# A change to a kernel

A Trainium2 kernel in raw Bass. Each change is traced through the code before it is run; then its result is given, and at the end why.

## The inputs

From the reference program:

~~~python
kernel_name = 'mk_xattn_ffn_d2_seqx_r4_1ad2f1'
~~~

The reference program's inputs, by name, type and shape:

~~~text
x: float32 [32, 256, 256]
ctx_768: float32 [32, 77, 192]
L0_xattn_Wq: float32 [256, 1024]
L0_xattn_Wk: float32 [192, 1024]
L0_xattn_Wv: float32 [192, 1024]
L0_xattn_Wo: float32 [1024, 256]
L0_xattn_bo: float32 [256]
L0_ffn_w_gate: int32 [768, 256]
L0_ffn_w_up: int32 [768, 256]
L0_ffn_w_down: int32 [256, 768]
L1_xattn_Wq: float32 [256, 1024]
L1_xattn_Wk: float32 [192, 1024]
L1_xattn_Wv: float32 [192, 1024]
L1_xattn_Wo: float32 [1024, 256]
L1_xattn_bo: float32 [256]
L1_ffn_rhs: float32 [256, 256]
~~~

## The kernel

This version passes the check below. Parts that the changes do not touch are left out, as marked.

~~~python
from contextlib import ExitStack
import numpy as np
import concourse.bass as bass
from concourse import mybir
ALU = mybir.AluOpType
ACT = mybir.ActivationFunctionType
# ... lines 7 to 12 stand in the diff
HEADS, DH = 16, 64
UNITS = 4
HPU = HEADS // UNITS
PPU = HPU // 2
EPS = 1e-5
INT8_MAX = 127.0
MAGIC = 1.5 * 2.0 ** 23
def xattn_ffn_kernel(nc, x, ctx, wq0, wk0, wv0, wo0, bo0, w_gate, w_up, w_down,
                     wq1, wk1, wv1, wo1, bo1, rhs, out):
    B, NQ, D = x.shape
    NK, DC = ctx.shape[1], ctx.shape[2]
    INNER = HEADS * DH
    HID = w_gate.shape[0]
    QT = NQ // P
    KT = D // P
    MT = INNER // P
# ... lines 29 to 33 left out
    HG = HB * NK
    GRP = 2 * HG
# ... lines 36 to 38 left out
    SUBV = [(t * P, min(P, GRP - t * P)) for t in range(VR)]
# ... lines 40 to 42 left out
    W_UP = 64.0
    Q_DOWN, O_DOWN = DH ** -0.5 / W_UP, 1.0 / W_UP
    H_UP = 0.5
    HID_SCALE = 0.5 * H_UP / INT8_MAX ** 2
    FFN_SCALE = 1.0 / (H_UP * INT8_MAX)
    stack = ExitStack()
    with stack:
        def sb(name, shape, dt, where=stack):
            return where.enter_context(nc.sbuf_tensor(name, shape, dt))
        def sem(name):
            return stack.enter_context(nc.semaphore(name))
        keys_d = [nc.dram_tensor(f"keys_{l}", (P, B, 2, 2, HALF, NK), F16).ap() for l in range(2)]
        vals_d = [nc.dram_tensor(f"vals_{l}", (2, TOK, INNER), F16).ap() for l in range(2)]
        mid_d = nc.dram_tensor("mid_x", (B, NQ, D), F32).ap()
        nrm_d = nc.dram_tensor("mid_n", (B, NQ, D), F32).ap()
        ident = sb("ident", [P, P], F32)
        ident16 = sb("ident16", [P, P], F16)
        half_neg = sb("half_neg", [P, QT], F32)
        eps = sb("eps", [P, QT], F32)
        wq_h = [sb(f"wq_h{l}", [P, KT, INNER], F16) for l in range(2)]
# ... lines 63 to 69 stand in the diff
        rhs_q = sb("rhs_q", [P, KT, D], F16)
        rhs_sb = sb("rhs_sb", [P, D], F32)
        x_pair = sb("x_pair", [P, 2, QT * D], F32)
        x_in, xn = (x_pair[:, i, :].rearrange("p (t d) -> p t d", d=D) for i in range(2))
        st1 = sb("st1", [P, QT, 6], F32)
        mv1 = sb("mv1", [P, QT, 2], F32)
        ve1 = sb("ve1", [P, QT], F32)
        rs1 = sb("rs1", [P, QT], F32)
        psum = stack.enter_context(nc.psum_tensor("psum", [P, 8, 512], F32))
        x16 = sb("x16", [P, QT, 2, D], F16)
        xT = [sb(f"xT{i}", [P, QT, 2, KT, P], F16) for i in range(2)]
        kb = [sb(f"kb{g}", [P, 2, 2, HALF, NK], F16) for g in range(2)]
        qT_h = [sb(f"qT_h{i}", [P, PPU, NQ], F16) for i in range(2)]
        qT_l = [sb(f"qT_l{i}", [P, PPU, NQ], F16) for i in range(2)]
        p16 = [sb(f"p16_{i}", [P, QT, 2, HPU, P], F16) for i in range(2)]
        nmr = [sb(f"nmr{i}", [P, QT], F32) for i in (1, 2, 3)]
# ... lines 86 to 88 left out
        OA = psum[:, 5, :].rearrange("p (t d) -> p t d", d=D)
# ... lines 90 to 114 left out
        c0h, c0l, c1 = ([ct[i][:, k, :] for i in range(2)] for k in range(3))
        c1t = sb("c1t", [P, HG], F16, early)
        qo_land = sb("qo_land", [P, 2, INNER], F32, early)
        int_land = sb("int_land", [P, 6, HID], I32, early)
        rhs_raw = sb("rhs_raw", [P, KT * D], F32, early)
        ks = [sb(f"ks{i}", [P, HB, 2, 2, HALF, NK], F16, early) for i in range(2)]
        s_z = sem("s_z")
        s_k = [sem(f"s_k{j}") for j in range(8)]
        s_kh = sem("s_kh")
        s_kl = sem("s_kl")
        s_kp = sem("s_kp")
        s_ri = [sem(f"s_ri{i}") for i in range(6)]
        s_rr = sem("s_rr")
        s_ro = [sem(f"s_ro{i}") for i in range(8)]
        s_int = sem("s_int")
# ... lines 130 to 135 stand in the diff
        s_st, s_mv, s_ve, s_rs, s_xn = (sem(f"s_{a}") for a in ("st", "mv", "ve", "rs", "xn"))
        kv_items = []
        for l, (wk, wv) in enumerate(((wk0, wv0), (wk1, wv1))):
            for k, w in ((0, wk), (2, wv)):
                kv_items.append(([(w[0:P, :], 0, P)], kf_h[k][l][:, :], kf_l[k][l][:, :], P))
                kv_items.append(([(w[P:DC, :], 0, DCR), (w[P:DC, :], DCR, DCR)],
                                 kf_h[k + 1][l][:, :], kf_l[k + 1][l][:, :], P))
        kv_raw = 2 * [raw[:, 0, :], raw[:, 1, :], raw_f2[:, 0:INNER], x_pair[:, :, :].rearrange("p i c -> p (i c)")]
        qo_items = []
        for l, (wq, wo) in enumerate(((wq0, wo0), (wq1, wo1))):
            for k in range(2):
                qo_items.append((wq[k * P:(k + 1) * P, :], wq_h[l][:, k, :], wq_l[l][:, k, :], W_UP))
                src = wo[k * 4 * P:(k + 1) * 4 * P, :].rearrange("(t p) d -> p t d", p=P)
                qo_items.append((src, wo_h[l][:, 4 * k:4 * k + 4, :].rearrange("p t d -> p (t d)"),
                                 wo_l[l][:, 4 * k:4 * k + 4, :].rearrange("p t d -> p (t d)"), W_UP))
        turned = []
        for w, wT in ((w_gate, wgT), (w_up, wuT)):
            for a in range(2):
                src = w[a * 3 * P:(a + 1) * 3 * P, :].rearrange("(t p) d -> p t d", p=P)
                turned.append((src, [wT[:, k, a * 3 * P:(a + 1) * 3 * P].rearrange("p (t q) -> p t q", q=P)
# ... lines 156 to 172 left out
        HALVES = INNER // 512
# ... lines 174 to 180 left out
        LATE_T = VR - LATE // HALVES
# ... lines 182 to 225 left out
        def load_keys(sp, g, b, l):
            for a in range(2):
                rows = slice(a * DH, (a + 1) * DH)
                sp.dma_start(kb[g][rows, a].rearrange("p r m k -> p (r m k)"),
                             keys_d[l][rows, b, g].rearrange("p r m k -> p (r m k)")).then_inc(s_kb[g], 16)
# ... lines 231 to 238 left out
        def turn(pe, dst, src):
            for k in range(KT):
                for t in range(QT):
                    last = pe.transpose(dst[:, k, t * P:(t + 1) * P], src[:, t, k * P:(k + 1) * P],
                                        (ident if src.dtype == F32 else ident16)[:, :])
            return last
        def product(pe, o, w, x, halved, **flags):
            if not halved:
                return pe.matmul(o, w, x, **flags)
            for b in range(2):
                last = pe.matmul(o[b * DH:(b + 1) * DH], w[:, b * DH:(b + 1) * DH], x, **flags)
            return last
        def queries(pe, u, l, b, o, halved):
            for a in range(PPU):
                w = slice((u * PPU + a) * P, (u * PPU + a + 1) * P)
# ... lines 254 to 256 left out
                for q, (ww, part, k) in enumerate(terms):
                    last = product(pe, oo, ww[:, k, w], xT[home(b)][:, :, part, k, :], halved, start=(q == 0),
                                   stop=(q == len(terms) - 1))
            last.then_inc(s_q, 1)
        def high(act, dst, src, scale=1.0):
            return act.activation(dst, src, ACT.Copy, scale=scale)
        def normalise(act, dst, src, rs, k, s_done):
            for t in range(QT):
                act.activation(dst[:, t, :], src[:, t, :], ACT.Identity, scale=rs[:, t:t + 1],
                               bias=nmr[k][:, t:t + 1]).then_inc(s_done, 1)
# ... lines 267 to 270 left out
        def low(dve, dst, src, hi):
            return dve.tensor_tensor(dst, src, hi, ALU.subtract)
        def low_q(dve, i, src):
            return dve.scalar_tensor_tensor(out=qT_l[i][:, :, :], in0=src, scalar=Q_DOWN, in1=qT_h[i][:, :, :],
                                            op0=ALU.mult, op1=ALU.subtract)
        def normalise_rows(dve, k, dst, src, mv, rs, count, s_done):
            dve.wait_ge(s_inv[k], count)
            dve.sem_inc(s_stgo[k], 1)
            for t in range(QT):
                dve.tensor_scalar(dst[:, t, :], src[:, t, :], mv[:, t, 0:1], rs[:, t:t + 1], ALU.subtract,
                                  ALU.mult).then_inc(s_done, 1)
        def spreads(dve, src, st, s_done):
            for t in range(QT):
                dve.bn_stats(st[:, t, :], src[:, t, :]).then_inc(s_done, 1)
        def moments(dve, k, st, mv, ve, s_spread, s_done, b):
# ... lines 286 to 290 left out
            dve.tensor_scalar(ve[:, :], mv[:, :, 1], EPS, None, ALU.add).then_inc(s_var[k], 1)
# ... lines 292 to 297 left out
        def shift(pool, k, mv, rs, count):
            pool.tensor_scalar(nmr[k][:, :], mv[:, :, 0], -1.0, None, ALU.mult).then_inc(s_neg[k], 1)
            pool.wait_ge(s_inv[k], count)
            pool.wait_ge(s_neg[k], count)
            pool.tensor_tensor(nmr[k][:, :], nmr[k][:, :], rs[:, :], ALU.mult).then_inc(s_nmr[k], 1)
# ... lines 303 to 309 left out
        with nc.Block() as block:
            @block.sync
            def _(sp):
                def load_half(n):
                    for (t0, rows), t in zip(SUB, range(3)):
                        src = ctx_t[n * HG + t0:n * HG + t0 + rows, :]
                        sp.dma_start(cx[n][0:rows, t, 0:DC], src).then_inc(s_cx[n], 16)
                def load_group(g):
                    t1 = (VR - 1) * P
                    src = ctx_t[g * GRP:(g + 1) * GRP, :]
                    sp.dma_start(cg[:, 0:VR - 1, :], src[0:t1, :].rearrange("(t p) c -> p t c", p=P)).then_inc(s_cg, 16)
                    sp.dma_start(cg[0:GRP - t1, VR - 1, :], src[t1:GRP, :]).then_inc(s_cg, 16)
# ... lines 322 to 330 left out
                    for k, dst in enumerate(dsts):
                        sp.dma_start_transpose(dst, w16[j % 4][:, k * n:(k + 1) * n]).then_inc(s_wd[j], 16)
                def load_item(j):
                    for src, p0, n in kv_items[j][0]:
                        sp.dma_start(kv_raw[j][p0:p0 + n, :], src).then_inc(s_k[j], 16)
                load_half(0)
                load_item(0)
                load_item(1)
                load_half(1)
                for j in range(2, 4):
                    load_item(j)
                for j in range(4, 8):
                    sp.wait_ge(s_kl, j - 3)
                    load_item(j)
                    if j == 5:
                        sp.wait_ge(s_ct, 4)
# ... lines 347 to 353 stand in the diff
                    sp.dma_start(keys_d[l][:, b0:b0 + HB].rearrange("p b g r m k -> p (b g r m k)"),
                                 ks[half][:, :, :, :, :, :].rearrange("p b g r m k -> p (b g r m k)")).then_inc(
                                     s_sk[half], 16)
                def store_values(i, l, t):
                    t0, rows = SUBV[t]
                    sp.wait_ge(s_kvf, RING + i * KVT + l * KVL + 2 * MT + (t + 1) * HALVES)
                    for part in range(2):
                        sp.dma_start(vals_d[l][part, i * GRP + t0:i * GRP + t0 + rows, :],
                                     vs[0:rows, part, t, :]).then_inc(s_sv[t], 16)
                for i in range(NG - 1):
                    if 1 <= i:
                        sp.wait_ge(s_cgl, 2 * i)
                        load_group(i + 1)
                    for l in range(2):
                        for half in range(2):
                            store_keys(i, l, half)
# ... lines 370 to 404 left out
            def _(pool):
# ... lines 406 to 411 left out
                for n in range(2):
                    pool.wait_ge(s_cx[n], 48)
                    for rows, ts in ((P, slice(0, 2)), (SUB[2][1], slice(2, 3))):
                        pool.tensor_copy(cx[n][0:rows, ts, DC:2 * P], cx[n][0:rows, ts, P:DC]).then_inc(s_cxd, 1)
                for done, j in ((0, 6), (3, 7)):
                    _, hi, lo, rows = kv_items[j]
                    pool.wait_ge(s_k[j], 16 * len(kv_items[j][0]))
                    pool.tensor_scalar(kv_raw[j], kv_raw[j], W_UP, None, ALU.mult).then_inc(s_kp, 1)
                    pool.wait_ge(s_kp, done + 1)
                    pool.tensor_copy(hi, kv_raw[j]).then_inc(s_kp, 1)
                    pool.wait_ge(s_kp, done + 2)
                    pool.tensor_tensor(lo, kv_raw[j][0:rows, :], hi[0:rows, :], ALU.subtract).then_inc(s_kp, 1)
# ... lines 424 to 427 left out
                def load_ints(j):
                    d, src = int_land[:, j, :], turned[j][0]
                    if len(src.shape) == 3:
                        d = d.rearrange("p (t d) -> p t d", d=D)
                    pool.dma_start(d, src).then_inc(s_ri[j], 16)
                def load_qo(k):
# ... lines 434 to 437 left out
                    d, src = qo_raw[k], qo_items[k][0]
                    if len(src.shape) == 3:
                        d = d.rearrange("p (t d) -> p t d", d=D)
                    pool.dma_start(d, src).then_inc(s_ro[k], 16)
                def paced(j):
                    pool.wait_ge(s_kvf, RING + j)
                load_qo(0)
                load_qo(1)
                paced(KVL + 6)
                load_qo(2)
                load_qo(3)
                for k in range(0, NT, 2):
                    for j in range(k, k + 2):
                        paced(INTS_FROM[j])
                        load_ints(j)
                    if k + 4 < NQO:
                        load_qo(k + 4)
# ... lines 455 to 460 stand in the diff
                pool.tensor_tensor(rs1[:, :], ve1[:, :], half_neg[:, :], ALU.pow).then_inc(s_rs, 1)
                inverse(pool, 0, ve1, rs1, 1)
                shift(pool, 0, mv1, rs1, 1)
            @block.scalar
            def _(act):
                def kv_high(j):
                    act.wait_ge(s_k[j], 16 * len(kv_items[j][0]))
                    act.activation(kv_items[j][1], kv_raw[j], ACT.Copy, scale=W_UP).then_inc(s_kh, 1)
                def split_half(n):
                    at, par = slice(n % 2 * HG, (n % 2 + 1) * HG), n // 2 % 2
                    act.wait_ge(s_ct, 2 * n + 1)
                    act.activation(c0h[par][:, at], psum[:, 0, 0:HG], ACT.Copy).then_inc(s_ch, 1)
                    act.wait_ge(s_ct, 2 * n + 2)
                    after(act, s_cl, 2 * n)
                    act.activation(c1t[DCR:P, :], psum[DCR:P, 1, 0:HG], ACT.Copy).then_inc(s_ch, 1)
# ... lines 476 to 521 left out
            def _(dve):
                def kv_low(j):
                    _, hi, lo, rows = kv_items[j]
                    dve.wait_ge(s_kh, j + 1)
                    dve.scalar_tensor_tensor(out=lo, in0=kv_raw[j][0:rows, :], scalar=W_UP, in1=hi[0:rows, :],
                                             op0=ALU.mult, op1=ALU.subtract).then_inc(s_kl, 1)
                def split_half(n):
                    at, par = slice(n % 2 * HG, (n % 2 + 1) * HG), n // 2 % 2
                    dve.wait_ge(s_ch, 3 * n + 1)
                    dve.tensor_tensor(c0l[par][:, at], psum[:, 0, 0:HG], c0h[par][:, at],
                                      ALU.subtract).then_inc(s_cl, 1)
                    dve.wait_ge(s_ch, 3 * n + 3)
                    dve.tensor_tensor(c1[par][DCR:P, at], psum[DCR:P, 1, 0:HG], c1t[DCR:P, :],
                                      ALU.subtract).then_inc(s_cl, 1)
# ... lines 536 to 541 left out
                def low_tile(i, j, l, kind, a, b):
                    dve.wait_ge(s_kvh, i * KVT + j + 1)
                    dve.scalar_tensor_tensor(out=kv_place(1, kind, a, b), in0=kv_source(j, kind, a), scalar=O_DOWN,
                                             in1=kv_place(0, kind, a, b), op0=ALU.mult,
                                             op1=ALU.subtract).then_inc(s_kvf, 1)
# ... lines 547 to 564 left out
                def qo_low(k):
                    _, hi, lo, scale = qo_items[k]
                    dve.wait_ge(s_wh, k + 1)
                    dve.scalar_tensor_tensor(out=lo, in0=qo_raw[k], scalar=scale,
                                             in1=hi, op0=ALU.mult, op1=ALU.subtract).then_inc(s_wl, 1)
                def scales_of_rhs():
                    dve.wait_ge(s_rt, 1)
                    rt = psum[:, 0, :].rearrange("p (t d) -> p t d", d=D)
                    dve.tensor_reduce(r_amax[:, :], rt, AX_X, ALU.max, apply_absolute_value=True).then_inc(s_rq, 1)
                    dve.wait_ge(s_rq, 1)
                    dve.tensor_scalar(r_scale[:, :], r_amax[:, :], 1e-12, 1.0 / INT8_MAX, ALU.max,
                                      ALU.mult).then_inc(s_rq, 1)
# ... lines 577 to 580 left out
                    for t in range(KT):
                        dve.tensor_scalar(r_q[:, t, :], rt[:, t, :], r_inv[:, t:t + 1], INT8_MAX, ALU.mult,
                                          ALU.min).then_inc(s_rq, 1)
                def round_rhs():
                    dve.wait_ge(s_rq, 5)
                    dve.tensor_scalar(r_q2, r_q, -INT8_MAX, MAGIC, ALU.max, ALU.add).then_inc(s_rq, 1)
                    dve.wait_ge(s_rq, 6)
                    dve.tensor_scalar(r_q, r_q2, MAGIC, None, ALU.subtract).then_inc(s_rq, 1)
                def spread_scale(t):
# ... lines 590 to 593 left out
                    dve.tensor_scalar(r_sp, ident[:, :], 0.0, r_scale[:, t:t + 1], ALU.mult, ALU.add).then_inc(s_rq, 1)
                def place_rhs():
                    dve.wait_ge(s_rt, 2)
                    dve.tensor_copy(rhs_q[:, :, :], psum[:, 1, :].rearrange("p (t d) -> p t d", d=D)).then_inc(s_rq, 1)
                for i in range(NG):
                    for j, tile in enumerate(in_first_part(i)):
# ... lines 600 to 619 left out
                        if (i, j) == (3, 2):
                            dve.wait_ge(s_rt, 4)
                            dve.tensor_copy(rhs_sb[:, :], psum[:, 0, 0:D]).then_inc(s_rq, 1)
# ... lines 623 to 628 left out
                        if (i, j) == (3, 18):
                            dve.wait_ge(s_rs, 1)
                            for t in range(QT):
                                dve.tensor_scalar(xn[:, t, :], x_in[:, t, :], mv1[:, t, 0:1], rs1[:, t:t + 1],
                                                  ALU.subtract, ALU.mult).then_inc(s_xn, 1)
# ... lines 634 to 647 left out
            def _(pe):
                def turn_half(n):
# ... lines 650 to 652 left out
                    for k in range(2):
                        for (t0, rows), t in zip(SUB, range(3)):
                            last = pe.transpose(psum[:, k, t0:t0 + rows], cx[n % 2][0:rows, t, k * P:(k + 1) * P],
                                                ident[0:rows, 0:rows])
# ... lines 657 to 673 left out
                def tile_product(i, j, l, kind, a, b):
# ... lines 675 to 687 left out
                    if kind == "k":
                        w, ts = slice(a * P, (a + 1) * P), slice(b * HG, (b + 1) * HG)
# ... lines 690 to 692 left out
                    else:
                        w = slice(b * 512, (b + 1) * 512)
                        ts = slice(SUBV[a][0], SUBV[a][0] + SUBV[a][1])
# ... lines 696 to 701 left out
                def turn_rhs():
                    pe.wait_ge(s_rr, 16)
                    pe.wait_ge(s_cl, 4)
                    for t in range(KT):
                        for k in range(KT):
                            last = pe.transpose(psum[:, 0, t * D + k * P:t * D + (k + 1) * P],
                                                rhs_raw[:, k * D + t * P:k * D + (t + 1) * P], ident[:, :])
                    last.then_inc(s_rt, 1)
                def turn_back():
                    pe.wait_ge(s_rq, 7)
                    for k in range(KT):
                        for t in range(KT):
                            last = pe.transpose(psum[:, 1, k * D + t * P:k * D + (t + 1) * P],
# ... lines 715 to 747 left out
        x_res = sb("x_res", [P, QT, D], F32)
# ... lines 749 to 757 left out
        x1 = sb("x1", [P, QT, D], F32)
# ... lines 759 to 762 left out
        yn = sb("yn", [P, QT, D], F32)
        x2 = sb("x2", [P, QT, D], F32)
        x216 = sb("x216", [P, QT, 2, D], F16)
        x2T = sb("x2T", [P, QT, 2, KT, P], F16)
        th = sb("th", [P, 2, NQ], F32)
        sg = sb("sg", [P, 2, NQ], F32)
        hf = sb("hf", [P, 2, NQ], F32)
        hT_h = sb("hT_h", [P, HC, NQ], F16)
        hT_l = sb("hT_l", [P, HC, NQ], F16)
        am = sb("am", [P, QT, 2], F32)
        am_n, step_n = sb("am_n", [P, QT], F32), sb("step_n", [P, QT], F32)
        lsc = sb("lsc", [P, QT], F32)
        linv = sb("linv", [P, QT], F32)
        q_a = sb("q_a", [P, QT, D], F32)
        q_i = sb("q_i", [P, QT, D], F16)
        qiT = sb("qiT", [P, KT, NQ], F16)
        ya = sb("ya", [P, QT, D], F32)
# ... lines 780 to 786 stand in the diff
        s_s, s_m, s_e, s_r = sem("s_s"), sem("s_m"), sem("s_e"), sem("s_r")
        s_p, s_ph, s_pl = sem("s_p"), sem("s_ph"), sem("s_pl")
        s_pt = [sem(f"s_pt{i}") for i in range(UNITS)]
        s_pv, s_oh, s_ol, s_oa = sem("s_pv"), sem("s_oh"), sem("s_ol"), sem("s_oa")
        s_st2, s_mv2, s_x2 = sem("s_st2"), sem("s_mv2"), sem("s_x2")
        s_st3, s_mv3, s_yn = sem("s_st3"), sem("s_mv3"), sem("s_yn")
        s_x216h, s_x216l, s_x2d = sem("s_x216h"), sem("s_x216l"), sem("s_x2d")
        s_g, s_th, s_sg, s_hf, s_hh = sem("s_g"), sem("s_th"), sem("s_sg"), sem("s_hf"), sem("s_hh")
        s_hlp, s_hld = sem("s_hlp"), sem("s_hld")
        s_d, s_yx, s_yd = sem("s_d"), sem("s_yx"), sem("s_yd")
        s_y, s_ys = sem("s_y"), sem("s_ys")
        s_am, s_ls, s_li, s_qa, s_qi = sem("s_am"), sem("s_ls"), sem("s_li"), sem("s_qa"), sem("s_qi")
        s_qt, s_qe, s_a1, s_ya, s_ysum, s_yo = (sem(f"s_{a}") for a in ("qt", "qe", "a1", "ya", "ysum", "yo"))
        mid_rows = mid_d.rearrange("b (t p) d -> b p t d", p=P)
        out_rows = out.rearrange("b (t p) d -> b p t d", p=P)
        n_rows = nrm_d.rearrange("b (t p) d -> b p t d", p=P)
# ... lines 803 to 877 left out
        def bodies(eng, body, steps=(2, 2)):
            done = 0
            for (first, last), step in zip(LOOPS, steps):
                for h in range(done, first):
# ... lines 882 to 885 left out
                done = last
            for h in range(done, NB + 2):
                body(h, h, *kinds[h])
        with nc.Block() as block:
            @block.sync
            def _(sp):
                def load_values(g, at, l):
                    src = vals_d[l].rearrange("r k c -> k r c")[bass.ds(at, NK), :,
                                                               g * 2 * HPU * DH:(g + 1) * 2 * HPU * DH]
                    sp.dma_start(vb[g][:, :, :], src).then_inc(s_vb[g], 16)
                def store_late_values(t):
                    t0, rows = SUBV[t]
                    sp.wait_ge(s_kvf, RING + LATE_BASE + (t - LATE_T + 1) * HALVES)
                    for part in range(2):
                        sp.dma_start(vals_d[1][part, (NG - 1) * GRP + t0:(NG - 1) * GRP + t0 + rows, :],
                                     vs[0:rows, part, t, :]).then_inc(s_sv[t], 16)
# ... lines 902 to 922 left out
                sp.wait_ge(s_bo, 32)
                def body(h, like, lay, plan):
# ... lines 925 to 938 left out
                    for u in range(UNITS):
                        turning = lay[(u - 1) // UNITS] is not None
                        if u == 0 and lay[-1] is not None:
                            after(sp, s_x1, h - 1)
                            if lay[-1] == 1:
                                sp.wait_ge(s_y, 16 * (h - 1 - B + 2))
                            sp.dma_start(x_res[:, :, :], batch_of(x_src[lay[-1]], b_res)).then_inc(s_xr, 16)
# ... lines 946 to 992 left out
            def _(pe):
                def scores(k, u, k_need):
# ... lines 995 to 1000 left out
                    for t in range(QT):
                        for a in range(PPU):
                            at = slice((t * PPU + a) * NK, (t * PPU + a + 1) * NK)
                            for q, (w, part) in enumerate(terms):
                                done = (t, a, q) == (QT - 1, PPU - 1, len(terms) - 1)
                                for b in range(2):
                                    rows = slice(b * DH, (b + 1) * DH)
                                    last = pe.matmul(SC[:, b, at], w[rows, a, t * P:(t + 1) * P],
                                                     kb[u // 2][rows, b, part, u % 2 * PPU + a, :],
                                                     start=(q == 0), stop=(q == len(terms) - 1))
                                    if done:
                                        last.then_inc(s_s, 1)
                def project(k, u, l):
                    pe.wait_ge(s_ol, k + 1)
                    for t in range(QT):
                        for a in range(PPU):
                            ts, m = slice(t * P, (t + 1) * P), u * PPU + a
                            for q, (oo, ww) in enumerate(((oT_h[u % 2], wo_h[l]), (oT_l[u % 2], wo_h[l]),
                                                          (oT_h[u % 2], wo_l[l]))):
                                first = u == 0 and t == 0 and a == 0 and q == 0
# ... lines 1021 to 1026 stand in the diff
                    pe.wait_ge(s_vb[u // 2], v_need)
                    if o is OV:
                        after(pe, s_ol, k)
                    else:
                        pe.wait_ge(s_e, QT * UNITS * NB)
                    pe.wait_ge(s_pt[u], p_need)
                    for a in range(PPU):
                        for q, (part, pp) in enumerate(((0, 0), (0, 1), (1, 0))):
                            for b in range(2):
                                hd = 2 * a + b
                                c = (u % 2 * HPU + hd) * DH
                                at = pp * HPU + a
                                last = pe.matmul(o[b * DH:(b + 1) * DH, a, :].rearrange("p (t q) -> p t q", q=P),
                                                 vb[u // 2][:, part, c:c + DH],
                                                 pT[u][0:NK, b, at:at + PPU + 1:PPU, :], start=(q == 0), stop=(q == 2))
                    last.then_inc(s_pv, 1)
                def gate_up(c, o):
                    for a, w in ((0, wgT), (1, wuT)):
                        oo = o[:, a, :].rearrange("p (t q) -> p t q", q=P)
                        terms = [(k, part) for k in range(KT) for part in range(2)]
                        for q, (k, part) in enumerate(terms):
                            last = product(pe, oo, w[:, k, c * P:(c + 1) * P], x2T[:, :, part, k, :], True,
                                           start=(q == 0), stop=(q == len(terms) - 1))
                    last.then_inc(s_g, 1)
                def down(t, o):
                    terms = [(c, hh) for c in range(HC) for hh in (hT_h, hT_l)]
                    for q, (c, hh) in enumerate(terms):
                        last = product(pe, o[:, 0, :], hh[:, c, t * P:(t + 1) * P], wdT[:, c, :], True, start=(q == 0),
                                       stop=(q == len(terms) - 1))
                    last.then_inc(s_d, 1)
                def quantised(t, o):
                    for k in range(KT):
                        last = product(pe, o[:, 0, :], qiT[:, k, t * P:(t + 1) * P], rhs_q[:, k, :], True,
                                       start=(k == 0), stop=(k == KT - 1))
                    last.then_inc(s_a1, 1)
                def late_values(e):
                    if e >= 2:
                        pe.wait_ge(s_kvf, RING + LATE_BASE + e - 1)
                    t0, rows = SUBV[LATE_T + e // HALVES]
                    w = slice(e % HALVES * 512, (e % HALVES + 1) * 512)
                    h0, l0, h1 = (ct1[:, k, t0:t0 + rows] for k in range(3))
# ... lines 1068 to 1072 left out
                def body(h, like, lay, plan):
# ... lines 1074 to 1079 left out
                    for u in range(UNITS):
# ... lines 1081 to 1111 left out
                        if four is not None:
                            if u == 0:
                                after(pe, s_x1, h - 1)
# ... lines 1115 to 1117 left out
                            if like == 2:
                                pe.wait_ge(s_kvf, RING + LATE_BASE + LATE - 1)
                            gate_up(0, bank("gu", 0))
                        if u == 2 and lay[-3] == 0:
                            down(1, bank("down", 1))
                        if u == 2 and lay[-2] == 0:
                            if like == 2:
                                pe.wait_ge(s_kvf, RING + LATE_BASE + LATE)
                            gate_up(1, bank("gu", 1))
                        if u == 2 and lay[-2] == 1:
                            pe.wait_ge(s_qi, h - 1 - B)
                            turn(pe, as_f16(bank("turned_q", 0)), q_i).then_inc(s_qt, 1)
                        if three is not None and (like, u) != (NB, 2):
                            weigh_values(n + u - 3, (u - 3) % UNITS, 16 * (h + (u - 3) // UNITS + 1),
                                         32 * (h + (u - 3) // UNITS + 1), OV)
                        if (like, u) in LATE_AT:
# ... lines 1134 to 1139 stand in the diff
                def body(h, like, lay, plan):
                    n = UNITS * h
                    def bank(*use):
                        return RG[plan[use][0]]
                    def tanh_gate(c, b):
                        k = HC * b + c
                        act.wait_ge(s_g, k + 1)
                        after(act, s_sg, k - 1)
                        act.activation(th[:, c % 2, :], bank("gu", c)[:, 0, :], ACT.Tanh,
                                       scale=G_SCALE).then_inc(s_th, 1)
                    def high_hidden(c, b):
                        act.wait_ge(s_hf, HC * b + c + 1)
                        if c == 0:
                            after(act, s_d, QT * b)
                        high(act, hT_h[:, c, :], hf[:, c % 2, :]).then_inc(s_hh, 1)
# ... lines 1155 to 1159 left out
                    def exponentials(k, i, t):
                        act.wait_ge(s_m, QT * k + t + 1)
                        after(act, s_p, QT * (k - 2) + t + 1)
                        for b in range(HPU):
                            last = act.activation(ex[i][:, t, b, :], SC[:, t, b * NK:(b + 1) * NK], ACT.Exp,
                                                  bias=nmax[i][:, t, b:b + 1], accum_out=den[i][:, t, b:b + 1])
                        last.then_inc(s_e, 1)
                    for u in range(UNITS):
# ... lines 1168 to 1197 left out
                        if u == 2 and lay[-2] == 1 and like <= NB:
                            act.wait_ge(s_li, h - 1 - B)
                            after(act, s_qi, h - 2 - B)
                            for t in range(QT):
                                act.activation(q_a[:, t, :], x2[:, t, :], ACT.Copy, scale=linv[:, t:t + 1],
                                               bias=MAGIC).then_inc(s_qa, 1)
# ... lines 1204 to 1239 left out
            def _(dve):
                def body(h, like, lay, plan):
# ... lines 1242 to 1244 left out
                    def sigmoid_gate(c, b):
                        dve.wait_ge(s_th, HC * b + c + 1)
                        dve.scalar_tensor_tensor(out=sg[:, c % 2, :], in0=th[:, c % 2, :], scalar=1.0,
                                                 in1=bank("gu", c)[:, 0, :], op0=ALU.add,
                                                 op1=ALU.mult).then_inc(s_sg, 1)
                    def hidden(c, b):
# ... lines 1251 to 1256 left out
                        dve.scalar_tensor_tensor(out=hf[:, c % 2, :], in0=o[:, 1, :], scalar=HID_SCALE,
                                                 in1=sg[:, c % 2, :], op0=ALU.mult, op1=ALU.mult).then_inc(s_hf, 1)
# ... lines 1259 to 1261 left out
                    def out_rows(t):
                        dve.wait_ge(s_d, QT * (h - 3) + t + 1)
                        dve.wait_ge(s_yx, h - 2)
                        dve.scalar_tensor_tensor(out=y[:, t, :], in0=bank("down", t)[:, 0, :], scalar=FFN_SCALE,
                                                 in1=y[:, t, :], op0=ALU.mult, op1=ALU.add).then_inc(s_yd, 1)
                    def quantising_scale(g):
                        dve.wait_ge(s_am, g + 1)
                        dve.tensor_scalar(lsc[:, :], am_n[:, :] if like == NB + 1 else am[:, :, 0], 1e-12, 1.0 / INT8_MAX, ALU.max,
                                          ALU.mult).then_inc(s_ls, 1)
# ... lines 1271 to 1279 left out
                    for u in range(UNITS):
                        if u == 0 and lay[-2] == 0:
                            dve.wait_ge(s_x1, h - 1)
# ... lines 1283 to 1296 left out
                        if u == 2 and lay[-2] == 1:
                            dve.wait_ge(s_qa, QT * (h - 1 - B))
                            after(dve, s_qt, h - 2 - B)
                            dve.tensor_scalar(q_i[:, :, :], q_a[:, :, :], MAGIC + INT8_MAX, MAGIC,
                                              ALU.min, ALU.subtract).then_inc(s_qi, 1)
# ... lines 1302 to 1305 left out
                        if late_tile(like, u) is not None:
                            e = late_tile(like, u)
                            dve.wait_ge(s_kvh, LATE_BASE + e + 1)
                            dve.scalar_tensor_tensor(out=late_place(1, e), in0=late_bank(e), scalar=O_DOWN,
                                                     in1=late_place(0, e), op0=ALU.mult,
                                                     op1=ALU.subtract).then_inc(s_kvf, 1)
# ... lines 1312 to 1325 left out
                        if u == 0 and lay[-2] == 1:
                            dve.wait_ge(s_x1, h - 1)
                            spreads(dve, x1, st2, s_st2)
                            moments(dve, 1, st2, mv2, ve2, s_st2, s_mv2, h - 2)
                        if u == 0 and like == NB + 1:
                            for t in range(QT):
                                dve.tensor_scalar(x2[:, t, :], x1[:, t, :], mv2[:, t, 0:1], None,
                                                  ALU.subtract).then_inc(s_x2, 1)
# ... lines 1334 to 1338 left out
                            dve.tensor_tensor(am_n[:, :], am[:, :, 0], rs2[:, :], ALU.mult).then_inc(s_am, 1)
                            quantising_scale(h - 2 - B)
                            dve.wait_ge(s_li, h - 1 - B)
                            dve.tensor_tensor(step_n[:, :], linv[:, :], rs2[:, :], ALU.mult).then_inc(s_end, 1)
                            dve.wait_ge(s_end, 2)
                            for t in range(QT):
                                dve.tensor_scalar(q_a[:, t, :], x2[:, t, :], step_n[:, t:t + 1], MAGIC, ALU.mult,
                                                  ALU.add).then_inc(s_qa, 1)
# ... lines 1347 to 1358 left out
                            sigmoid_gate(5, h - 3)
                        if u == 1 and lay[-3] == 0:
                            hidden(5, h - 3)
                        if u == 3 and lay[-2] == 1:
                            for t in range(QT):
                                dve.wait_ge(s_a1, QT * (h - 2 - B) + t + 1)
                                dve.scalar_tensor_tensor(out=ya[:, t, :], in0=bank("quant", t)[:, 0, :],
                                                         scalar=lsc[:, t:t + 1], in1=rhs_sb[:, :], op0=ALU.mult,
                                                         op1=ALU.mult).then_inc(s_ya, 1)
                        if u == 1 and lay[1] == 1:
                            dve.wait_ge(s_xh, h + 3 - B)
                            low(dve, turned_rows(like + 1, 1),
                                bank("turned_x", 0).rearrange("p k (t q) -> p t k q", q=P),
                                turned_rows(like + 1, 0)).then_inc(s_xl, 1)
                        if u == 1 and lay[-2] == 1 and like <= NB:
                            dve.wait_ge(s_x2, QT * (h - 1))
# ... lines 1375 to 1384 stand in the diff
                            dve.tensor_scalar(qiT[:, :, :], as_f16(bank("turned_q", 0)), -INT8_MAX, None,
                                              ALU.max).then_inc(s_qe, 1)
                        if u == 2 and lay[-3] == 0:
                            out_rows(1)
                        if u == 0 and lay[-3] == 0:
                            hidden(4, h - 3)
                        if u == 3 and lay[-2] == 0:
                            sigmoid_gate(2, h - 2)
                            hidden(2, h - 2)
                            sigmoid_gate(3, h - 2)
                            hidden(3, h - 2)
                        if lay[0] is not None and not (u == 2 and lay[-2] == 0):
                            reciprocals(n + u, u % 2, 0)
                        if u == 0 and lay[-2] == 0:
                            normalise_rows(dve, 1, x2, x1, mv2, rs2, h - 1, s_x2)
                        if u == 3 and lay[-2] == 1:
                            dve.wait_ge(s_ya, QT * (h - 1 - B))
                            after(dve, s_yo, 16 * (h - 2 - B))
                            dve.tensor_tensor(yo[:, :, :], ya[:, :, :], x1[:, :, :], ALU.add).then_inc(s_ysum, 1)
                        if u == 2 and lay[-3] == 0:
                            dve.wait_ge(s_yd, QT * (h - 2))
                            spreads(dve, y, st3, s_st3)
                        if u == 2 and lay[-2] == 0:
                            sigmoid_gate(1, h - 2)
                        if u == 2 and lay[-2] == 0:
# ... lines 1410 to 1416 stand in the diff
                            if lay[-1] == 0 or like == B + 1:
                                after(dve, s_yx, h - 1)
                            dve.scalar_tensor_tensor(out=x1[:, :, :], in0=OA, scalar=O_DOWN, in1=x_res[:, :, :],
                                                     op0=ALU.mult, op1=ALU.add).then_inc(s_x1, 1)
                bodies(dve, body, (1, 2))
            @block.gpsimd
            def _(pool):
                def body(h, like, lay, plan):
                    def low_hidden(c, b):
                        pool.wait_ge(s_hh, HC * b + c + 1)
                        pool.tensor_tensor(hT_l[:, c, :], hf[:, c % 2, :], hT_h[:, c, :],
                                           ALU.subtract).then_inc(s_hlp, 1)
                    def weights_of(b, v, t):
                        k = UNITS * b + v
                        i = v % 2
                        pool.wait_ge(s_r, QT * k + t + 1)
                        after(pool, s_pl, QT * (k - 1) + t + 1)
                        r = rden[i][:, t, :].unsqueeze(2).to_broadcast([P, HPU, NK])
                        pool.tensor_tensor(pr[:, t, :, :], ex[i][:, t, :, :], r, ALU.mult).then_inc(s_p, 1)
                    def low_of(b, v, t):
                        d = p16[v % 2]
                        pool.wait_ge(s_ph, QT * (UNITS * b + v) + t + 1)
                        pool.tensor_tensor(d[:, t, 1, :, 0:NK], pr[:, t, :, :], d[:, t, 0, :, 0:NK],
                                           ALU.subtract).then_inc(s_pl, 1)
                    def probabilities(b, v, t, between=None):
                        k = UNITS * b + v
                        weights_of(b, v, t)
                        pool.wait_ge(s_p, QT * k + t + 1)
                        after(pool, s_pt[(v - 2) % UNITS], 32 * (b + v // 2))
                        pool.tensor_copy(p16[v % 2][:, t, 0, :, 0:NK], pr[:, t, :, :]).then_inc(s_ph, 1)
                        if between is not None:
                            low_hidden(*between)
                        low_of(b, v, t)
# ... lines 1450 to 1459 stand in the diff
                            weights_of(h - 1, 3, 1)
                            low_of(h - 1, 3, 0)
                            low_of(h - 1, 3, 1)
                        elif lay[(u - 1) // UNITS] is not None:
                            probabilities(h + (u - 1) // UNITS, (u - 1) % UNITS, 1,
                                          (5, h - 3) if u == 1 and lay[-3] == 0 else None)
                        elif u == 1 and lay[-3] == 0:
                            low_hidden(5, h - 3)
                        if u == 0 and lay[-3] == 0:
                            low_hidden(3, h - 3)
                        if u == 3 and lay[-2] == 0:
                            after(pool, s_y, 16 * (h - 1))
                            after(pool, s_yn, QT * (h - 2))
                            pool.wait_ge(s_x1, h - 1)
                            pool.tensor_copy(y[:, :, :], x1[:, :, :]).then_inc(s_yx, 1)
# ... lines 1475 to 1512 left out
~~~

## The check

Each version is built for the chip and then run in the instruction-level simulator with its race detector on. The run must end, and the outputs must be finite and agree with the reference within bounds. A version can fail by a data race, a semaphore race, a deadlock, NaN or inf, wrong values, a read of memory that it has not written, or a refusal by the build. The simulator fills memory that was never written with NaN and refuses most reads of bytes that still belong to an earlier tile.

## Change 1, to the kernel above

~~~diff
--- before.py
+++ after.py
@@ -7,6 +7,7 @@
 F32 = mybir.dt.float32
 F32R = mybir.dt.float32r
 F16 = mybir.dt.float16
+BF16 = mybir.dt.bfloat16
 I32 = mybir.dt.int32
 AX_X = mybir.AxisListType.X
 P = 128
@@ -63,7 +64,9 @@
         wq_l = [sb(f"wq_l{l}", [P, KT, INNER], F16) for l in range(2)]
         wo_h = [sb(f"wo_h{l}", [P, MT, D], F16) for l in range(2)]
         wo_l = [sb(f"wo_l{l}", [P, MT, D], F16) for l in range(2)]
-        bo_b = [sb(f"bo_b{l}", [P, D], F32) for l in range(2)]
+        bo_b = sb("bo_b", [P, 2, D], F32)
+        bo_rows = sb("bo_rows", [P, 2, D], BF16)
+        pick = sb("pick", [P, P], BF16)
         wgT = sb("wgT", [P, KT, HID], F16)
         wuT = sb("wuT", [P, KT, HID], F16)
         wdT = sb("wdT", [P, HC, D], F16)
@@ -130,6 +133,7 @@
         s_wh = sem("s_wh")
         s_wl = sem("s_wl")
         s_bo = sem("s_bo")
+        s_pick, s_split = sem("s_pick"), sem("s_split")
         s_rq = sem("s_rq")
         s_rt = sem("s_rt")
         s_x = sem("s_x")
@@ -347,7 +351,7 @@
                         load_group(1)
                 for l, bo in enumerate((bo0, bo1)):
                     src = bo.rearrange("(o d) -> o d", o=1).to_broadcast([P, D])
-                    sp.dma_start(bo_b[l][:, :], src).then_inc(s_bo, 16)
+                    sp.dma_start(bo_b[:, l, :], src).then_inc(s_bo, 16)
                 def store_keys(i, l, half):
                     sp.wait_ge(s_kvf, RING + i * KVT + l * KVL + (half + 1) * MT)
                     b0 = (2 * i + half) * HB
@@ -455,6 +459,27 @@
                         load_qo(k + 5)
                 pool.dma_start(rhs_raw[:, :].rearrange("p (t d) -> p t d", d=D),
                                rhs.rearrange("(t p) d -> p t d", p=P)).then_inc(s_rr, 16)
+                def split_bias():
+                    pool.memset(pick[:, :], 0.0).then_inc(s_pick, 1)
+                    pool.wait_ge(s_pick, 1)
+                    for r in range(3):
+                        pool.memset(pick[r * 32:r * 32 + 1, :], 1.0).then_inc(s_pick, 1)
+                    mid, rest = slice(32, 64), slice(64, P)
+                    pool.wait_ge(s_bo, 32)
+                    pool.tensor_scalar(bo_b[:, :, :], bo_b[:, :, :], W_UP, None, ALU.mult).then_inc(s_split, 1)
+                    pool.wait_ge(s_split, 1)
+                    pool.tensor_copy(bo_rows[:, :, :], bo_b[:, :, :]).then_inc(s_split, 1)
+                    pool.wait_ge(s_split, 2)
+                    pool.tensor_tensor(bo_b[:, :, :], bo_b[:, :, :], bo_rows[:, :, :], ALU.subtract).then_inc(s_split, 1)
+                    pool.wait_ge(s_split, 3)
+                    for rows in (mid, rest):
+                        pool.tensor_copy(bo_rows[rows, :, :], bo_b[rows, :, :]).then_inc(s_split, 1)
+                    pool.wait_ge(s_split, 5)
+                    pool.tensor_tensor(bo_b[rest, :, :], bo_b[rest, :, :], bo_rows[rest, :, :],
+                                       ALU.subtract).then_inc(s_split, 1)
+                    pool.wait_ge(s_split, 6)
+                    pool.tensor_copy(bo_rows[rest, :, :], bo_b[rest, :, :]).then_inc(s_split, 1)
+                split_bias()
                 pool.wait_ge(s_mv, QT)
                 pool.tensor_tensor(ve1[:, :], mv1[:, :, 1], eps[:, :], ALU.add).then_inc(s_ve, 1)
                 pool.wait_ge(s_ve, 1)
@@ -780,7 +805,7 @@
         y = sb("y", [P, QT, D], F32)
         yo = sb("yo", [P, QT, D], F32)
         s_vb = [sem(f"s_vb{g}") for g in range(2)]
-        s_xr, s_xb, s_x1 = sem("s_xr"), sem("s_xb"), sem("s_x1")
+        s_xr, s_x1 = sem("s_xr"), sem("s_x1")
         s_nl = sem("s_nl")
         s_end = sem("s_end")
         s_sgo = sem("s_sgo")
@@ -1021,6 +1046,9 @@
                                 last = product(pe, OA[:, t, :], oo[:, a, ts], ww[:, m, :], l == 0 or u != 1,
                                                start=first, stop=(u == UNITS - 1 and a == PPU - 1 and q == 2),
                                                skip_group_check=True)
+                        if u == 1 - l:
+                            product(pe, OA[:, t, :], pick, bo_rows[:, l, :], True, start=False, stop=False,
+                                    skip_group_check=True)
                     if u == UNITS - 1:
                         last.then_inc(s_oa, 1)
                 def weigh_values(k, u, v_need, p_need, o):
@@ -1134,6 +1162,8 @@
                             late_values(LATE_AT.index((like, u)))
                 for j in range(NT):
                     pe.wait_ge(s_wd[j], 16 * len(turned[j][1]))
+                pe.wait_ge(s_pick, 4)
+                pe.wait_ge(s_split, 7)
                 bodies(pe, body, (1, 1))
             @block.scalar
             def _(act):
@@ -1375,10 +1405,6 @@
                             dve.tensor_reduce(am[:, :, 0], x2[:, :, :], AX_X, ALU.max,
                                               apply_absolute_value=True).then_inc(s_am, 1)
                             quantising_scale(h - 2 - B)
-                        if u == 2 and lay[-1] == 1:
-                            dve.wait_ge(s_xr, 16 * h)
-                            bias = bo_b[lay[-1]][:, :].unsqueeze(1).to_broadcast([P, QT, D])
-                            dve.tensor_tensor(x_res[:, :, :], x_res[:, :, :], bias, ALU.add).then_inc(s_xb, 1)
                         if u == 2 and lay[-2] == 1:
                             dve.wait_ge(s_qt, h - 1 - B)
                             after(dve, s_a1, QT * (h - 2 - B))
@@ -1410,7 +1436,7 @@
                             hidden(1, h - 2)
                         if u == 3 and lay[-1] is not None:
                             dve.wait_ge(s_oa, h)
-                            dve.wait_ge(s_xb, h)
+                            dve.wait_ge(s_xr, 16 * h)
                             after(dve, s_x2, QT * (h - 1))
                             if lay[-2] == 1:
                                 dve.wait_ge(s_ysum, h - 1 - B)
@@ -1450,10 +1476,6 @@
                     for u in range(UNITS):
                         if u == 0 and lay[-3] == 0:
                             low_hidden(2, h - 3)
-                        if u == 2 and lay[-1] == 0:
-                            pool.wait_ge(s_xr, 16 * h)
-                            bias = bo_b[lay[-1]][:, :].unsqueeze(1).to_broadcast([P, QT, D])
-                            pool.tensor_tensor(x_res[:, :, :], x_res[:, :, :], bias, ALU.add).then_inc(s_xb, 1)
                         if (like, u) == (NB - 1, 3):
                             weights_of(h, 2, 1)
                         elif (like, u) == (NB, 0):
~~~

### Trace

1. The hunks in order.
- `BF16` is added.
- `bo_b` becomes one [128, 2, D] fp32 tensor. `bo_rows` [128, 2, D] and `pick` [128, 128], both bf16, are new.
- `s_pick` and `s_split` are new.
- The two bias loads write `bo_b[:, l, :]`, still on `s_bo`.
- `split_bias` on GpSimd writes `pick`, `bo_b` and `bo_rows`.
- `s_xb` is removed.
- `project` gains a matmul pair per `t` into `OA` (bank 5) when `u == 1 - l`.
- PE waits `s_pick >= 4` and `s_split >= 7` before `bodies`.
- The DVE bias add into `x_res` is removed.
- The `x1` instruction waits `s_xr >= 16 * h` in place of `s_xb >= h`.
- The GpSimd bias add into `x_res` is removed.

2. Shapes. `range(2)` over `k` in `qo_items` covers `wq_h[l][:, k, :]`, so KT = 2 and D = 256. `OA` is one bank of 512 columns split by D, so QT = 2. `bo_b` is 2048 bytes a partition, as the two old tensors were. `bo_rows` adds 1024 bytes and `pick` 256, in all 1280 bytes. Allocations stand in omitted lines, so the total cannot be formed.

3. `pick`. The full `memset` takes `s_pick` to 1, and `pool.wait_ge(s_pick, 1)` precedes the three row memsets on partitions 0, 32 and 64. These start on quadrant edges, touch disjoint partitions and take the count to 4. PE waits for 4, the total, so the order among the three does not matter. All 128 partitions are written before the first read.

4. `s_bo`. Two DMAs give 16 each, and `pool.wait_ge(s_bo, 32)` waits for the total. The Trainium skill, DMA: Bandwidth & Descriptors, warns that a partial count on a shared semaphore can be met by the other DMA; 32 is the full count of both, which no partial completion reaches. Can this wait close a cycle? The loads issue on SP before the store loop, behind `s_kl` and `s_ct`, which depend on nothing GpSimd does after `split_bias`. The wait is satisfiable.

5. `s_split` by hand.
- Scale by `W_UP` in place: 1.
- Wait 1, copy to `bo_rows`, all partitions: 2.
- Wait 2, subtract in place: 3.
- Wait 3, copies on 32:64 and 64:128, disjoint: 4 and 5.
- Wait 5, subtract on 64:128: 6.
- Wait 6, copy on 64:128: 7.
No wait asks for 4. Every read after write and every overwrite of `bo_rows` (read by the subtracts) has a wait in front. PE's 7 equals the total.

6. Operands on GpSimd. All are in SBUF. The slices start at 32 with 32 partitions and at 64 with 64 partitions. Both inputs of each `tensor_tensor` start on the same partition. The fp32 minus bf16 form has exact fp32 arithmetic on a converted input.

7. Values. With v = 64 × bias: partition 0 of `bo_rows` holds hi = bf16(v), partition 32 holds mid = bf16(v − hi), partition 64 holds bf16(v − hi − mid). The matmul gives out[m, d] = sum over k of `pick[k, m] * bo_rows[k, l, d]`, the sum of those three rows, about 24 bits of v. Could a zero weight meet NaN? The other 125 partitions were written by the full copy at count 2 from a fully loaded broadcast, so they are finite. `wo_h` and `wo_l` carry `W_UP`, and `x1` is `OA * O_DOWN + x_res` with `O_DOWN` = 1/64, so the bias arrives at scale 1, as before.

8. The new call. `product(pe, OA[:, t, :], pick, bo_rows[:, l, :], True, ...)` takes the halved branch, which only uses `w[:, b * DH:(b + 1) * DH]`, so the bare handle `pick` is sliced before it reaches `matmul`. Each matmul has a [128, 64] stationary operand, a [128, 256] moving operand, both bf16, and output on partitions 0:64 or 64:128, 256 fp32 columns inside bank 5.

9. Accumulation bits. `first` holds only at u = 0, t = 0, a = 0, q = 0. The Trainium skill, PSUM — Partial Sum Buffer, says such a matmul clears the bits of the whole bank on the quadrants it writes, and a later one without the flag overwrites where clear and adds where set. At u = 0 `halved` is true, so both halves are cleared.
- l = 1, u = 0: t = 0 runs six products, then the bias adds on columns 0:256, bits set. At t = 1 the first product overwrites columns 256:512, and the bias follows at the end of that `t`, at the indentation of `for a`, so it adds.
- l = 0, u = 1: all bits are set, so it adds.
The bias enters once per `t` per batch. It never runs at u = 3, so it never follows a `stop`, and `last` is not rebound by the new call.

10. Neighbours on PE. Is the bias matmul covered by `s_oa`? The increment sits on the last product at u = 3. The Trainium skill, TensorE: Matmul & The Clock Gate, states that matmuls start and end in program order, so it is. All writes use one row tile of 128 partitions, so no row-tile collision arises. The guard against DVE's read of the previous `OA` precedes the u = 0 products, which precede the bias; that guard is unchanged.

11. Removed blocks. They took `s_xr >= 16 * h`, twice, and the increments of `s_xb`. The only printed wait on `s_xb` is replaced. The `x1` instruction now waits for the same count under `lay[-1] is not None`, which covers both layers. Could the next load fill the count? It is issued behind `after(sp, s_x1, h - 1)`, so one load is in flight at a time and the overwrite of `x_res` still follows its reader. Did GpSimd gain an ordering through the removed wait? It learned SP's `s_x1 >= h - 1` wait. Its copy into `y` has its own `s_y`, `s_yn` and `pool.wait_ge(s_x1, h - 1)`. Did DVE gain one through `s_xb`? It followed GpSimd's bias add and GpSimd's earlier compute instructions. The overwrite of `x1` after GpSimd's read keeps `after(dve, s_yx, h - 1)`. The DVE reads at u = 2 that follow keep `s_qt` and `s_a1`. `sp.wait_ge(s_bo, 32)` in the second block stays harmless.

12. Delay on GpSimd. `split_bias` stands before the `s_mv` wait and needs only `s_bo` and its own counts, so `s_rs` comes later but still comes.

13. Weighing. No fault follows from the printed lines. The riskiest new access is PE's read of `pick` and `bo_rows`, closed by `pe.wait_ge(s_pick, 4)` and `pe.wait_ge(s_split, 7)`. What remains possible is a refusal for 1280 more bytes of SBUF, then an ordering lost with `s_xb` in omitted lines. The version is expected to pass.

Verdict before the run: it passes the check (chance of passing: 82 in 100).

### Result

The version failed with a data race.

~~~text
RaceCondition: Serialization hazard (Pool instruction with Q7 core 0 writing SBUF partitions 32-47 then Pool instruction with Q7 core 2 writing SBUF partitions 32-47): the earlier instruction is Pool instruction #43 and engine Pool is only synchronized with Pool instructions through #41 when the current instruction issues; two Q7 cores both reading, or both writing, the same 16 SBUF partitions at the same time can corrupt data and hang the Pool engine (seen on trn2 hardware). Make the Pool engine wait for the earlier instruction's completion before it issues the current one.
Earlier instruction:
I-329 :  PL Memset out=[dt.bfloat16@pick_set+4096:[[128, 1], [1, 128]]] mode=Const constant=16256  update:S[s_pick]++1
Current instruction:
I-332 :  PL TensorScalarPtr wait:S[s_bo]>=32 out=[dt.float32@bo_b_set:[[512, 128], [1, 512]]] in=[dt.float32@bo_b_set:[[512, 128], [1, 512]], 64] op0=AluOpType.mult reverse0=False op1=AluOpType.bypass reverse1=False apply_transpose=False is_tensor_scalar_addr=False is_scalar_tensor_tensor=False is_tensor_tensor_scan=False negate_second_output=False  update:S[s_split]++1
~~~

## Trying a fix

The three row memsets in `split_bias` start on partitions 0, 32 and 64. The Q7 cores are counted from an operand's start partition, so instruction #43, at offset 4096 = 32 * 128 elements (row 32), has core 0 writing partitions 32-47. The `W_UP` scale I-332 starts at partition 0, so its core 2 writes 32-47. `pool.wait_ge(s_pick, 1)` covers only the full memset, #41, and `s_bo` says nothing of GpSimd. The added `memset` of row `r * 32` sets this off; row 64 has the same clash with core 4. The scale needs a wait for `s_pick` at 4. The same slip stands at the end: the last `tensor_copy` on `rest` puts core 0 on 64-79, and the `ve1` instruction, starting at partition 0, uses core 4 there behind only `s_mv`. It needs `s_split` at 7. The `mid` and `rest` copies touch disjoint partitions and need nothing between them.

~~~diff
--- before.py
+++ after.py
@@ -466,4 +466,5 @@
                         pool.memset(pick[r * 32:r * 32 + 1, :], 1.0).then_inc(s_pick, 1)
                     mid, rest = slice(32, 64), slice(64, P)
+                    pool.wait_ge(s_pick, 4)
                     pool.wait_ge(s_bo, 32)
                     pool.tensor_scalar(bo_b[:, :, :], bo_b[:, :, :], W_UP, None, ALU.mult).then_inc(s_split, 1)
@@ -480,4 +481,5 @@
                     pool.wait_ge(s_split, 6)
                     pool.tensor_copy(bo_rows[rest, :, :], bo_b[rest, :, :]).then_inc(s_split, 1)
+                    pool.wait_ge(s_split, 7)
                 split_bias()
                 pool.wait_ge(s_mv, QT)
~~~

Both counts are totals made by GpSimd instructions issued before the wait: 1 + 3 on `s_pick` and 7 on `s_split`. So neither wait can deadlock, and each change of start partition on shared partitions is now preceded by a completion. No space is added. The remaining risk is a fault that the first one hid, most likely an ordering lost with `s_xb` in omitted lines, or the accumulation of the bias in `OA`; neither looks likely. Chance of passing: 85 in 100.

The patched version passed the check.

The run confirms that the patched version passes; it was not run on a chip. The patch cures the reported pair by real order. The wait for `s_split` at 7 follows from the same rule, but no run tested either hunk alone. GpSimd gives up the overlap of the row memsets with the scaling, and of the last copy with the `ve1` instruction. The bias matmuls stay as the change made them.

## Why change 1 failed

The deciding rule comes from the message: two different Q7 cores must not both write, or both read, the same 16 partitions at once, even in different tensors. Program order on GpSimd alone is no barrier between cores. Before the change, the printed GpSimd compute instructions all started at partition 0, so each core kept to its own partitions. The message says that a chip can suffer corruption or a hang.

The trace in hindsight. Step 3 stopped short: "touch disjoint partitions and take the count to 4 ... so the order among the three does not matter". Those words hold, but the step checked the memsets only against each other and against PE, never against the next GpSimd instruction. Step 4 treated `pool.wait_ge(s_bo, 32)` as a DMA count and did not note that it says nothing about the memsets finishing. Step 10 examined neighbours on PE only. The unchecked assumption was that GpSimd instructions on different tensors need no ordering.

Step 5 called the copies on 32:64 and 64:128 "disjoint", and they are: they share no 16-partition group, and the patched version passes with no wait between them. Step 12 passed over the last copy's successor, the all-partition write of `ve1`, which no `s_split` wait ordered after that copy. The patched version adds that wait; whether its absence would be reported was not run. The semaphore counts themselves (4, 32, 7) are correct. Step 13's "No fault follows from the printed lines" was false, since both instructions of the reported pair were printed, with no wait for the row memsets between them. Its claim that only a refusal for space or an ordering lost with `s_xb` remained possible was false for the same reason.

To carry over. When GpSimd compute operands start at different partitions, count the cores from each start. Where two instructions have different cores both read, or both write, the same 16 partitions, even in different tensors, the later one must be ordered after the earlier one's completion. Check a new instruction against those before it as well as those after it. Where the same core serves the shared partitions in both, or where no 16-partition group is shared, this rule asks for no wait.
